# A change to a kernel

A Trainium2 kernel in raw Bass for eight cores. Each change is traced through the code before it is run; then its result is given, and at the end why.

## The kernel

This version passes the check below. Parts that the changes do not touch are left out, as marked.

~~~python
import numpy as np
import ml_dtypes
import concourse.bass as bass
import concourse.mybir as mybir
from concourse.bass_utils import run_bass_kernel_spmd
from contextlib import ExitStack
F32 = mybir.dt.float32
BF16 = mybir.dt.bfloat16
AF = mybir.ActivationFunctionType
ALU = mybir.AluOpType
AX = mybir.AxisListType
bfdt = ml_dtypes.bfloat16
D = 1024
H = 16
NP = H // 2
RANK = 16
MAGIC = 12582912.0
def _host_layout(inp, S):
    f32 = np.float32
    W_uq = np.asarray(inp["L0_attn_W_uq"], f32)
    W_uk = np.asarray(inp["L0_attn_W_uk"], f32)
    b_uq = np.asarray(inp["L0_attn_b_uq"], f32)
# ... lines 23 to 27 left out
    def cat_nope(W, b):
        Wc = np.zeros((W.shape[0], 128 * NP), f32)
        bc = np.zeros((128, NP), f32)
        for p in range(NP):
            Wc[:, 128 * p + 0:128 * p + 48] = W[:, 96 * p:96 * p + 48]
            Wc[:, 128 * p + 64:128 * p + 112] = W[:, 96 * p + 48:96 * p + 96]
            bc[0:48, p] = b[96 * p:96 * p + 48]
            bc[64:112, p] = b[96 * p + 48:96 * p + 96]
        return Wc, bc
    Wq_cat, bq_cat = cat_nope(W_uq, b_uq)
    Wk_cat, bk_cat = cat_nope(W_uk, b_uk)
    def jm(Wr, br):
        Wj = np.zeros((Wr.shape[0], 256), f32)
        bj = np.zeros((128, 2), f32)
        for h in range(16):
            for j in range(8):
                for blk in range(2):
                    Wj[:, 128 * blk + 16 * j + h] = Wr[:, 16 * h + 8 * blk + j]
                    bj[16 * j + h, blk] = br[16 * h + 8 * blk + j]
        return Wj, bj
# ... lines 48 to 78 left out
        a_l=np.asarray(inp["L0_ffn_a"], f32),
    )
SEMS = (
    "ld_small", "ld_buv", "ld_wdkv", "ld_wdq", "ld_wkr", "ld_wk", "ld_wuv", "ld_wq", "ld_tail",
    "ld_ht0", "ld_ht1", "ld_ht2", "ld_ht3", "ld_tabk", "ld_tabq", "st_cq0", "st_cq1", "st_rk",
    "ld_krot", "ld_cq", "st_rqa", "st_rqc",
    "ld_qr0", "ld_qr1", "ld_qr2", "ld_qr3", "ld_qr4", "ld_qr5", "ld_qr6", "ld_qr7",
    "ld_rec", "st_wo", "st_wf", "ld_wj0", "ld_wj1", "st_max", "ld_max",
    "ld_wo0", "ld_wo1", "ld_wo2", "ld_wo3", "ld_wf0", "ld_wf1", "ld_wf2", "ld_wf3", "ld_wfk",
    "ld_x0", "ld_x1", "st_x0", "st_x1", "st_out0", "st_out1",
    "ld_xe0", "ld_xe1", "ld_xe2", "ld_xe3", "st_end",
    "init", "bias_in", "x1b_done", "bias_e",
    "mm_ckv", "mm_cq", "mm_kr", "mm_kn", "mm_v", "s_done", "pv_done", "mm_misc",
    "mm_oe", "tr_e", "mm_ze", "mm_fe",
    "ev_ckv", "ev_cq", "ev_kr", "ev_kn", "exp_done", "ln_act", "x1b_e", "x1t_e", "fin_e", "lnr_e",
    "rope_k", "ev_v", "rope_q", "ev_misc", "den_free", "rec_done", "nrm_done", "ln_dve",
    "wj_free", "wq1", "wqz", "wscl", "add_e", "bn_e", "mv_e", "x1_e", "z_e", "nb_e",
)
def build_program(S):
    NQT = S // 512
    NKC = S // 128
    NSP = S // 512
    NPAIR = NQT * NP
    NG = NPAIR * NKC
    TU = NP * NKC
    LAST = NQT - 1
    nc = bass.Bass("TRN2", target_bir_lowering=False)
    dr = {}
    def din(name, shape, dt=F32):
        dr[name] = nc.dram_tensor(name, list(shape), dt, kind="ExternalInput").ap()
    din("h", (S, D))
# ... lines 110 to 133 left out
    out_d = nc.dram_tensor("out", [S, D], F32, kind="ExternalOutput").ap()
    def scratch(name, shape, dt):
        return nc.dram_tensor(name, list(shape), dt, kind="Internal").ap()
# ... lines 137 to 143 left out
    sbt = nc.alloc_sbuf_tensor
    Ksb = sbt("Ksb", [128, NP * S], BF16)
    Vsb = sbt("Vsb", [128, NKC * 1024], BF16)
    Qsb = sbt("Qsb", [128, NP * 512], BF16)
    Psb = sbt("Psb", [128, 4096], BF16)
    osb = sbt("osb", [128, 2 * NP * 512], BF16)
    wbuf = sbt("wbuf", [128, 8192], BF16)
    X = sbt("X", [128, 2048], F32)
    x1b = sbt("x1b", [128, 1024], BF16)
    wq_sb = sbt("wq_sb", [128, 1024], BF16)
    wqr_sb = sbt("wqr_sb", [128, 256], BF16)
    a_sb = sbt("a_sb", [128, 128], BF16)
    bpad_sb = sbt("bpad_sb", [128, 1024], BF16)
    bo_sb = sbt("bo_sb", [128, 1024], BF16)
    bf_sb = sbt("bf_sb", [128, 1024], BF16)
    ident_sb = sbt("ident_sb", [128, 128], BF16)
    ones_sb = sbt("ones_sb", [128, 32], BF16)
    cq_sb = sbt("cq_sb", [128, 512], BF16)
    cos_sb = sbt("cos_sb", [128, 512], BF16)
    sin_sb = sbt("sin_sb", [128, 512], BF16)
    qra = sbt("qra", [128, 512], BF16)
    qrs = sbt("qrs", [128, 512], BF16)
    qrc = sbt("qrc", [128, 512], BF16)
    rec = sbt("rec", [128, 256], F32)
    rbc = sbt("rbc", [128, 512], F32)
    zb_sb = sbt("zb_sb", [128, 128], BF16)
    bdkv_sb = sbt("bdkv_sb", [128, 1], F32)
    bdq_sb = sbt("bdq_sb", [128, 1], F32)
    bqc_sb = sbt("bqc_sb", [128, NP], F32)
    bkc_sb = sbt("bkc_sb", [128, NP], F32)
    bqr_sb = sbt("bqr_sb", [128, 2], F32)
    bkr_sb = sbt("bkr_sb", [128, 2], F32)
    eps_sb = sbt("eps_sb", [128, 1], F32)
    bns = sbt("bns", [128, 12], F32)
    mv = sbt("mv", [128, 2], F32)
    lnv = sbt("lnv", [128, 1], F32)
    rstd = sbt("rstd", [128, 1], F32)
    gmax = sbt("gmax", [128, 9], F32)
    scl = sbt("scl", [128, 3], F32)
    wjs = sbt("wjs", [128, 4 * 32], F32)
    assert nc.sbuf_bytes_remaining >= 0
    PS = nc.alloc_psum_tensor("PS", [128, 4096], F32)
    PSb = PS.ap().bitcast(BF16)
    def bank(b):
        return PS[:, 512 * b:512 * (b + 1)]
    def Xh(n, half):
        return X[:, 1024 * (n % 2) + 512 * half:1024 * (n % 2) + 512 * (half + 1)]
    def Xt(n):
        return X[:, 1024 * (n % 2):1024 * (n % 2 + 1)]
    def osb_pair(qt, p):
        o = 4096 * (qt % 2) + 512 * p
        return osb[:, o:o + 512]
    def osb_tok(qt, sub, c):
        o = 4096 * (qt % 2) + 512 * c + 128 * sub
        return osb[:, o:o + 128]
    def osb_sub(qt, sub):
        o = 4096 * (qt % 2)
        return osb[:, o:o + 4096].rearrange("p (c t) -> p c t", t=512)[
            :, :, 128 * sub:128 * (sub + 1)]
# ... lines 203 to 214 left out
    XE = [KsbF[:, 4096 + 1024 * i:4096 + 1024 * (i + 1)] for i in range(4)]
# ... lines 216 to 219 left out
    events = []
    def at(tile, t, st):
        events.append((tile * 256 + t, len(events), st))
    for qt in range(LAST):
        T = qt + 1
        ap_t = {}
        t = 10.0
        for sub in range(4):
# ... lines 228 to 233 left out
            at(T, e + 2, ("la", qt, 1, sub))
            at(T, e + 4, ("ap", qt, 1, sub))
            ap_t[sub] = e + 4
            at(T, e + 11.7, ("tr", qt, sub))
        t = 116.0
        for sub in range(4):
            at(T, t, ("z", qt, sub))
            t += 2.7
            for i in range(8):
                at(T, t, ("f", qt, sub, i // 4, i % 4))
                if sub == 3 and i >= 4:
                    at(T, t + 0.1, ("wo", qt, i % 4))
                t += 2.7
            e = t - 2.7
            at(T, e + 2, ("la", qt, 2, sub))
            at(T, e + 4, ("ap", qt, 2, sub))
            ap_t[4 + sub] = e + 4
        for n in range(8):
            at(T, ap_t[n - 2] + 4 if n >= 2 else 1.0 + n, ("xl", qt, 1 + n // 4, n % 4))
    for qt in range(1, NQT):
        T = qt - 1
        at(T, 99.0, ("qr", qt, 0))
        at(T, 101.0, ("qr", qt, 1))
        at(T, 103.0, ("rope", qt))
        for p in range(3):
            at(T, 106.0 + 2.5 * p, ("qp", qt, p))
        for p in range(3, 7):
            at(T, 222.0 + 4 * (p - 3) + (2 if p == 6 else 0), ("qp", qt, p))
        at(T + 1, 4.0, ("qp", qt, 7))
    for j in range(16):
        t = 16 + 7 * j if j < 8 else 96 + 10 * (j - 8)
        at(0, t, ("wj", j))
        at(0, (16 + 7 * (j - 2) if j < 10 else 96 + 10 * (j - 10)) + 2 if j >= 2 else 0.5, ("wl", j))
    at(0, 82, ("ws", 0))
    for c in range(4):
        at(0, 1.0, ("wo", -1, c))
    events.sort()
    bg_at = {}
    misc_no = {}
    n_misc = 0
    for k in range(2):
        misc_no["qr", 0, k] = n_misc
        n_misc += 1
    for p in range(NP):
        misc_no["qp", 0, p] = n_misc
        n_misc += 1
    for tm, _, st in events:
        g = int(tm) // 256 * TU + int((tm % 256) * TU / 256)
        bg_at.setdefault(min(g, NG - 1), []).append(st)
    for g in sorted(bg_at):
        for st in bg_at[g]:
            if st[0] in ("qr", "qp", "tr", "z") or (st[0] in ("o", "f") and st[4] == 3):
                misc_no[st] = n_misc
                n_misc += 1
    def misc_of(st):
        return misc_no[st[:4] + (3,)] if st[0] in ("o", "f") else misc_no[st]
    def ln_no(qt, ph, sub):
        return 8 * qt + 4 * (ph - 1) + sub
    ep_at = {}
    for P in range(NPAIR):
        for k, off in enumerate((1, 1, 1 + max(1, NKC // 5))):
            ep_at.setdefault(min((P + 1) * NKC + off, NG), []).append((P, k))
    with ExitStack() as ctx:
        sem = {n: ctx.enter_context(nc.semaphore(n)) for n in SEMS}
        block = ctx.enter_context(nc.Block())
        ld_ht = [sem["ld_ht%d" % b] for b in range(4)]
        st_cq = (sem["st_cq0"], sem["st_cq1"])
        ld_qr = [sem["ld_qr%d" % p] for p in range(8)]
        ld_wj = (sem["ld_wj0"], sem["ld_wj1"])
        ld_wo = [sem["ld_wo%d" % c] for c in range(4)]
        ld_wf = [sem["ld_wf%d" % c] for c in range(4)]
        ld_x = (sem["ld_x0"], sem["ld_x1"])
        st_x = (sem["st_x0"], sem["st_x1"])
        st_out = (sem["st_out0"], sem["st_out1"])
        ld_xe = [sem["ld_xe%d" % i] for i in range(4)]
        @block.sync
        def _(sp):
            for nm, dst in (("ident", ident_sb), ("bdkv", bdkv_sb), ("bdq", bdq_sb),
                            ("bq_cat", bqc_sb), ("bk_cat", bkc_sb),
                            ("bqr_jm", bqr_sb), ("bkr_jm", bkr_sb)):
                sp.dma_start(out=dst[:, :], in_=dr[nm]).then_inc(sem["ld_small"], 16)
            def tables_k(s):
                if s:
                    sp.wait_ge(sem["rope_k"], 5 * s)
                sp.dma_start(out=kcos, in_=dr["cosT"][:, 512 * s:512 * (s + 1)]
                             ).then_inc(sem["ld_tabk"], 16)
                sp.dma_start(out=ksin, in_=dr["sinT"][:, 512 * s:512 * (s + 1)]
                             ).then_inc(sem["ld_tabk"], 16)
            def q_step(st):
                qt, par = st[1], st[1] % 2
                tau = 512 * qt
                if st[0] == "qr" and st[2] == 0:
                    sp.wait_ge(st_cq[par], 16 * (qt // 2 + 1))
                    if qt:
                        sp.wait_ge(sem["mm_misc"], misc_no["qp", qt - 1, 7] + 1)
                        sp.wait_ge(sem["rope_q"], 5 * qt)
                    sp.dma_start(out=cq_sb[:, :], in_=cq_scr[:, tau:tau + 512]
                                 ).then_inc(sem["ld_cq"], 16)
                    sp.dma_start(out=cos_sb[:, :], in_=dr["cosT"][:, tau:tau + 512]
                                 ).then_inc(sem["ld_tabq"], 16)
                    sp.dma_start(out=sin_sb[:, :], in_=dr["sinT"][:, tau:tau + 512]
                                 ).then_inc(sem["ld_tabq"], 16)
                if st[0] == "rope":
                    sp.wait_ge(sem["ev_misc"], misc_no["qr", qt, 1] + 1)
                    sp.dma_start(out=rotq_scr[128:256, 512 * par:512 * (par + 1)],
                                 in_=qrc[:, :]).then_inc(sem["st_rqc"], 16)
                    sp.wait_ge(sem["rope_q"], 5 * qt + 5)
                    sp.dma_start(out=rotq_scr[0:128, 512 * par:512 * (par + 1)],
                                 in_=qra[:, :]).then_inc(sem["st_rqa"], 16)
                if st[0] == "qp":
                    p = st[2]
                    sp.wait_ge(sem["st_rqc"], 16 * (qt + 1))
                    sp.wait_ge(sem["st_rqa"], 16 * (qt + 1))
                    sp.wait_ge(sem["ev_misc"], misc_no[st] + 1)
                    for r0, hh in ((48, 2 * p), (112, 2 * p + 1)):
                        src = rotq_scr[:, 512 * par:512 * (par + 1)].rearrange(
                            "(b j s) c -> b j s c", b=2, j=8)[:, :, hh:hh + 1, :].rearrange(
                            "b j s c -> (b j s) c")
                        sp.dma_start(out=Qsb[r0:r0 + 16, 512 * p:512 * (p + 1)], in_=src
                                     ).then_inc(ld_qr[p], 16)
            Q0 = [("qr", 0, 0), ("qr", 0, 1), ("rope", 0)] + [("qp", 0, p) for p in range(NP)]
            tables_k(0)
            for s in range(NSP):
                tau = 512 * s
                sp.wait_ge(sem["ev_kr"], 2 * s + 2)
                sp.dma_start(out=rotk_scr[128:256, tau:tau + 512], in_=krc
                             ).then_inc(sem["st_rk"], 16)
                sp.wait_ge(sem["ev_cq"], s + 1)
                sp.dma_start(out=cq_scr[:, tau:tau + 512], in_=cqst[s % 2]
                             ).then_inc(st_cq[s % 2], 16)
                sp.wait_ge(sem["rope_k"], 5 * s + 5)
                sp.dma_start(out=rotk_scr[0:128, tau:tau + 512], in_=kra
                             ).then_inc(sem["st_rk"], 16)
                if s + 1 < NSP:
                    tables_k(s + 1)
                if s == 1:
                    q_step(Q0[0])
                sp.wait_ge(sem["st_rk"], 32 * (s + 1))
                sp.wait_ge(sem["ev_kn"], 8 * (s + 1))
                for r0, odd in ((48, 0), (112, 1)):
                    src = rotk_scr[:, tau:tau + 512].rearrange(
                        "(bj p two) c -> bj p two c", p=NP, two=2)[:, :, odd, :]
                    dst = Ksb[r0:r0 + 16, 0:NP * S].rearrange("r (p c) -> r p c", c=S)[
                        :, :, tau:tau + 512]
                    sp.dma_start(out=dst, in_=src).then_inc(sem["ld_krot"], 16)
                if s == 2:
                    for st in Q0[1:]:
                        q_step(st)
            def ep_step(P, k):
                if k == 1:
                    sp.wait_ge(sem["rec_done"], P + 1)
                    if P:
                        sp.wait_ge(sem["nrm_done"], P)
                    for hh in range(2):
                        for q in range(2):
                            for r in range(2):
                                sp.dma_start(
                                    out=rbc[64 * hh + 32 * r:64 * hh + 32 * (r + 1),
                                            256 * q:256 * (q + 1)],
                                    in_=rec[64 * hh + 32 * q:64 * hh + 32 * (q + 1), :]
                                ).then_inc(sem["ld_rec"], 16)
            def tail_step(st):
                if st[0] == "xl":
                    qt, ph, sub = st[1:]
                    n = ln_no(qt, ph, sub)
                    if n < 2:
                        sp.wait_ge(sem["wqz"], 8)
                    elif (n - 2) % 8 < 4:
                        sp.wait_ge(st_x[n % 2], 16 * (2 * ((n - 2) // 8) + (n - 2) % 4 // 2 + 1))
                        sp.wait_ge(sem["x1b_done"], 4 * ((n - 2) // 8) + (n - 2) % 4 + 1)
                    else:
                        sp.wait_ge(st_out[n % 2], 16 * (2 * ((n - 2) // 8) + (n - 2) % 4 // 2 + 1))
                    if ph == 1:
                        src = dr["h"][512 * qt + 128 * sub:512 * qt + 128 * (sub + 1), :]
                    else:
                        sp.wait_ge(st_x[sub % 2], 16 * (2 * qt + sub // 2 + 1))
                        src = x1_scr[128 * sub:128 * (sub + 1), :]
                    sp.dma_start(out=Xt(n), in_=src).then_inc(ld_x[n % 2], 16)
                if st[0] == "ap":
                    qt, ph, sub = st[1:]
                    n = ln_no(qt, ph, sub)
                    sp.wait_ge(sem["ln_dve"], 4 * n + 4)
                    if ph == 1:
                        sp.dma_start(out=x1_scr[128 * sub:128 * (sub + 1), :], in_=Xt(n)
                                     ).then_inc(st_x[n % 2], 16)
                    else:
                        sp.dma_start(out=out_d[512 * qt + 128 * sub:512 * qt + 128 * (sub + 1), :],
                                     in_=Xt(n)).then_inc(st_out[n % 2], 16)
                if st[0] == "wl":
                    j = st[1]
                    if j >= 10:
                        sp.wait_ge(sem["wqz"], j - 9)
                    elif j >= 2:
                        sp.wait_ge(sem["wj_free"], j - 1)
                    else:
                        sp.wait_ge(sem["mm_kr"], 2 * NSP)
                        sp.wait_ge(sem["mm_cq"], NSP)
                    sp.dma_start(out=Xt(j), in_=dr["W_ffn"][128 * (j % 8):128 * (j % 8 + 1), :]
                                 ).then_inc(ld_wj[j % 2], 16)
                if st[0] == "ws":
                    sp.wait_ge(sem["wscl"], 1)
                    sp.dma_start(out=max_scr[0:1, :], in_=gmax[:, 8:9]).then_inc(sem["st_max"], 16)
                    sp.wait_ge(sem["st_max"], 16)
                    sp.dma_start(out=wjs[:, :], in_=max_scr[0:1, :].partition_broadcast(128)
                                 ).then_inc(sem["ld_max"], 16)
                if st[0] == "wj" and st[1] >= 8:
                    c = st[1] - 8
                    sp.wait_ge(sem["wqz"], c + 1)
                    sp.dma_start(out=wf_p[:, 1024 * c:1024 * (c + 1)], in_=x1b[:, :]
                                 ).then_inc(sem["st_wf"], 16)
            for g in range(NG + 1):
                for P, k in ep_at.get(g, ()):
                    ep_step(P, k)
                for st in bg_at.get(g, ()):
                    if st[0] in ("qr", "qp", "rope"):
                        q_step(st)
                    else:
                        tail_step(st)
                if g == wfk_at:
                    sp.wait_ge(sem["s_done"], wfk_at)
                    for c in range(4):
                        sp.wait_ge(sem["st_wf"], 128)
                        sp.dma_start(out=wfk[:, 2048 * c:2048 * (c + 1)],
                                     in_=wf_p[:, 2048 * c:2048 * (c + 1)]
                                     ).then_inc(sem["ld_wfk"], 16)
                if g == xe_at:
                    sp.wait_ge(sem["s_done"], xe_at)
                    for i in range(4):
                        sp.dma_start(out=XE[i], in_=dr["h"][512 * LAST + 128 * i:
                                                            512 * LAST + 128 * (i + 1), :]
# ... lines 464 to 474 left out
        def _(gp):
            gp.dma_start(out=wdkv_sb, in_=dr["W_dkv"].rearrange("(c p) n -> p c n", p=128)
                         ).then_inc(sem["ld_wdkv"], 16)
            def load_h(s):
                b = s % 4
                if s >= 4:
                    gp.wait_ge(sem["mm_cq"], s - 3)
                if s >= 2:
                    gp.wait_ge(ld_ht[(s - 2) % 4], 32 * ((s - 2) // 4 + 1))
                for k in range(2):
                    gp.dma_start(
                        out=hTb[b][:, 2048 * k:2048 * (k + 1)].rearrange("p (c t) -> p c t", t=512),
                        in_=dr["hT"][512 * k:512 * (k + 1), 512 * s:512 * (s + 1)].rearrange(
                            "(c p) t -> p c t", p=128)).then_inc(ld_ht[b], 16)
# ... lines 489 to 502 left out
            gp.memset(zb_sb[:, :], 0.0).then_inc(sem["init"], 1)
            gp.memset(ones_sb[:, :], 1.0).then_inc(sem["init"], 1)
            for s in range(2, NSP):
                load_h(s)
# ... lines 507 to 511 left out
            for half in range(2):
# ... lines 513 to 515 left out
                ).then_inc(sem["st_wo"], 16)
            gp.wait_ge(sem["rope_k"], 5 * NSP)
            gp.dma_start(out=bo_sb[:, :], in_=dr["b_o"].partition_broadcast(128)
                         ).then_inc(sem["ld_tail"], 16)
            gp.dma_start(out=bf_sb[:, :], in_=dr["b_ffn"].partition_broadcast(128)
                         ).then_inc(sem["ld_tail"], 16)
            def tail_step(st):
                if st[0] == "xl":
                    qt, ph, sub = st[1:]
                    n = ln_no(qt, ph, sub)
                    if n == 0:
                        gp.wait_ge(sem["ld_tail"], 64)
                    gp.wait_ge(ld_x[n % 2], 16 * (n // 2 + 1))
                    gp.tensor_tensor(Xt(n), Xt(n), (bo_sb if ph == 1 else bf_sb)[:, :], op=ALU.add
                                     ).then_inc(sem["bias_in"], 1)
                if st[0] == "ap" and st[2] == 1:
                    qt, ph, sub = st[1:]
                    n = ln_no(qt, ph, sub)
                    gp.wait_ge(sem["ln_dve"], 4 * n + 4)
                    if n == 0:
                        gp.wait_ge(sem["st_wf"], 128)
                    elif sub:
                        gp.wait_ge(sem["mm_misc"], misc_no["tr", qt, sub - 1] + 1)
                    else:
                        gp.wait_ge(sem["mm_misc"], misc_no["tr", qt - 1, 3] + 1)
                    gp.tensor_copy(x1b[:, :], Xt(n)).then_inc(sem["x1b_done"], 1)
                if st[0] == "wo":
                    qt, c = st[1:]
                    if qt < 0:
                        gp.wait_ge(sem["st_wo"], 32)
                        gp.wait_ge(sem["mm_cq"], NSP)
                    else:
                        gp.wait_ge(sem["mm_misc"], misc_no["f", qt, 3, 1, 3] + 1)
                    gp.dma_start(out=wbuf[:, 2048 * c:2048 * (c + 1)],
                                 in_=wo_p[:, 2048 * c:2048 * (c + 1)]).then_inc(ld_wo[c], 16)
                if st[0] == "wf":
                    qt, c = st[1:]
                    gp.wait_ge(sem["st_wf"], 128)
                    gp.wait_ge(sem["mm_misc"], misc_no["o", qt, 3, 1, 3] + 1)
                    gp.dma_start(out=wbuf[:, 2048 * c:2048 * (c + 1)],
                                 in_=wf_p[:, 2048 * c:2048 * (c + 1)]).then_inc(ld_wf[c], 16)
            for g in range(NG):
                for st in bg_at.get(g, ()):
                    tail_step(st)
            gp.wait_ge(sem["pv_done"], NG)
            gp.memset(Vsb[:, 4096:4608], 0.0).then_inc(sem["init"], 1)
            for i in range(4):
                gp.wait_ge(ld_xe[i], 16)
                gp.wait_ge(sem["ld_tail"], 64)
                gp.tensor_tensor(XE[i], XE[i], bo_sb[:, :], op=ALU.add).then_inc(sem["bias_e"], 1)
            for i in range(4):
                gp.wait_ge(sem["x1_e"], i + 1)
                gp.tensor_tensor(XE[i], XE[i], bf_sb[:, :], op=ALU.add).then_inc(sem["bias_e"], 1)
        @block.tensor
        def _(pe):
            def q_step(st):
                qt = st[1]
                n = misc_no[st] if st[0] != "rope" else 0
                if st[0] == "qr":
                    blk = st[2]
                    if blk == 0:
                        pe.wait_ge(sem["ld_cq"], 16 * (qt + 1))
                        if qt == 0:
                            pe.wait_ge(sem["ld_wq"], 32)
                            pe.wait_ge(sem["ev_v"], 24)
                    if n:
                        pe.wait_ge(sem["ev_misc"], n)
                    pe.matmul(bank(7), wqr_sb[:, 128 * blk:128 * (blk + 1)], cq_sb[:, :]
                              ).then_inc(sem["mm_misc"], 1)
                if st[0] == "qp":
                    p = st[2]
                    pe.wait_ge(sem["ev_misc"], n)
                    pe.matmul(bank(7), wq_sb[:, 128 * p:128 * (p + 1)], cq_sb[:, :]
                              ).then_inc(sem["mm_misc"], 1)
            for s in range(NSP):
# ... lines 591 to 623 left out
                if s == 3:
                    pe.wait_ge(sem["ev_misc"], 10)
                for k in range(8):
                    if 8 * s + k >= 2:
# ... lines 628 to 631 left out
                    if 8 * s + k >= 2:
                        pe.wait_ge(sem["ev_v"], 8 * s + k - 1)
                    pe.matmul(bank(6 + half), ckv[:, 128 * i:128 * (i + 1)],
                              wuv_sb[:, 512 * half:512 * (half + 1)]).then_inc(sem["mm_v"], 1)
# ... lines 636 to 640 left out
            def tail_step(st):
                qt = st[1]
                if st[0] == "o":
                    sub, half, c2 = st[2:]
                    if c2 == 0:
                        pe.wait_ge(sem["ev_misc"], misc_of(st))
                    for c in (2 * c2, 2 * c2 + 1):
                        if sub == 0 and half == 0:
                            pe.wait_ge(sem["nrm_done"], NP * qt + c + 1)
                            if c % 2 == 0:
                                pe.wait_ge(ld_wo[c2], 16 * (qt + 1))
                        m = pe.matmul(bank(7), osb_tok(qt, sub, c),
                                      wbuf[:, 1024 * c + 512 * half:1024 * c + 512 * (half + 1)],
                                      start=(c == 0), stop=(c == 7))
                    if c2 == 3:
                        m.then_inc(sem["mm_misc"], 1)
                if st[0] == "tr":
                    sub = st[2]
                    pe.wait_ge(sem["ev_misc"], misc_no[st])
                    pe.wait_ge(sem["x1b_done"], 4 * qt + sub + 1)
                    for c in range(8):
                        t = pe.transpose(PSb[:, 7168 + 128 * c:7168 + 128 * (c + 1)],
                                         x1b[:, 128 * c:128 * (c + 1)], ident_sb[:, :])
                    t.then_inc(sem["mm_misc"], 1)
                if st[0] == "z":
                    sub = st[2]
                    pe.wait_ge(sem["ev_misc"], misc_no[st])
                    if qt == 0 and sub == 0:
                        pe.wait_ge(sem["ld_tail"], 64)
                    for c in range(8):
                        m = pe.matmul(PS[0:16, 3584:3712], a_sb[:, 16 * c:16 * (c + 1)],
                                      osb_tok(qt, sub, c), start=(c == 0), stop=(c == 7))
                    m.then_inc(sem["mm_misc"], 1)
                if st[0] == "f":
                    sub, half, c2 = st[2:]
                    if c2 == 0:
                        pe.wait_ge(sem["ev_misc"], misc_of(st))
                    if sub == 0 and half == 0:
                        pe.wait_ge(ld_wf[c2], 16 * (qt + 1))
                    for c in (2 * c2, 2 * c2 + 1):
                        pe.matmul(bank(7), osb_tok(qt, sub, c),
                                  wbuf[:, 1024 * c + 512 * half:1024 * c + 512 * (half + 1)],
                                  start=(c == 0), stop=False)
                    if c2 == 3:
                        pe.matmul(bank(7), zb_sb[:, :], bpad_sb[:, 512 * half:512 * (half + 1)],
                                  start=False, stop=True).then_inc(sem["mm_misc"], 1)
            def scores(g):
                qt, p, kc = g // TU, (g // NKC) % NP, g % NKC
                b0 = 1024 * (g % 2)
                if g == 0:
                    pe.wait_ge(sem["ev_ckv"], NSP)
                    pe.wait_ge(sem["ev_cq"], NSP)
                    pe.wait_ge(sem["ev_kr"], 2 * NSP)
                    pe.wait_ge(sem["ev_kn"], 8 * NSP)
                    pe.wait_ge(sem["ev_v"], 8 * NSP)
                    pe.wait_ge(sem["ld_krot"], 32 * NSP)
                if g >= 2:
                    pe.wait_ge(sem["exp_done"], g - 1)
                if kc == 0:
                    pe.wait_ge(ld_qr[p], 32 * (qt + 1))
                pe.matmul(PS[:, b0:b0 + 512], Ksb[0:64, S * p + 128 * kc:S * p + 128 * (kc + 1)],
                          Qsb[0:64, 512 * p:512 * (p + 1)], tile_position=(0, 0))
                pe.matmul(PS[:, b0 + 512:b0 + 1024],
                          Ksb[64:128, S * p + 128 * kc:S * p + 128 * (kc + 1)],
                          Qsb[64:128, 512 * p:512 * (p + 1)], tile_position=(64, 0)
                          ).then_inc(sem["s_done"], 1)
            def values(g):
                P, p, kc = g // NKC, (g // NKC) % NP, g % NKC
                first, last = kc == 0, kc == NKC - 1
                b0 = 2048 + 512 * (P % 2)
                p0 = 1024 * (g % 4)
                pe.wait_ge(sem["exp_done"], g + 1)
                if first and P >= 2:
                    pe.wait_ge(sem["nrm_done"], P - 1)
                for hh in range(2):
                    v0 = 1024 * kc + 128 * p + 64 * hh
                    pe.matmul(PS[64 * hh:64 * (hh + 1), b0:b0 + 512], Vsb[:, v0:v0 + 64],
                              Psb[:, p0 + 512 * hh:p0 + 512 * (hh + 1)], start=first, stop=last)
                if g == 0:
                    pe.wait_ge(sem["init"], 3)
                if first and P:
                    pe.wait_ge(sem["den_free"], P)
                for j in range(4):
                    m = pe.matmul(PS[32 * j:32 * (j + 1), 3072:3328], ones_sb[:, :],
                                  Psb[:, p0 + 256 * j:p0 + 256 * (j + 1)], start=first, stop=last)
                m.then_inc(sem["pv_done"], 1)
            for g in range(NG):
                scores(g)
                if g >= 2:
                    values(g - 2)
                for st in bg_at.get(g, ()):
                    if st[0] in ("qr", "qp"):
                        q_step(st)
                    else:
                        tail_step(st)
            values(NG - 2)
            values(NG - 1)
            pe.wait_ge(sem["exp_done"], NG)
            pe.wait_ge(sem["ev_misc"], n_misc)
            for i in range(4):
                for half in range(2):
                    for c in range(8):
                        if i == 0 and half == 0:
                            pe.wait_ge(sem["nrm_done"], NP * LAST + c + 1)
                            if c % 2 == 0:
                                pe.wait_ge(ld_wo[c // 2], 16 * (LAST + 1))
                        m = pe.matmul(bank(2 * i + half), osb_tok(LAST, i, c),
                                      wbuf[:, 1024 * c + 512 * half:1024 * c + 512 * (half + 1)],
                                      start=(c == 0), stop=(c == 7))
                    m.then_inc(sem["mm_oe"], 1)
            def turn(i):
                pe.wait_ge(sem["x1b_e"], i + 1)
                pe.wait_ge(sem["add_e"], 2 * i + 2)
                for c in range(8):
                    t = pe.transpose(PSb[:, 2048 * i + 128 * c:2048 * i + 128 * (c + 1)],
                                     x1be[i][:, 128 * c:128 * (c + 1)], ident_sb[:, :])
                t.then_inc(sem["tr_e"], 1)
            def lora(i):
                b0 = 1024 * i + 512
                pe.wait_ge(sem["x1t_e"], i + 1)
                for c in range(8):
                    m = pe.matmul(PS[0:16, b0:b0 + 128], a_sb[:, 16 * c:16 * (c + 1)],
                                  osb_tok(LAST, i, c), start=(c == 0), stop=(c == 7))
                m.then_inc(sem["mm_ze"], 1)
            def ffn(i):
                if i == 0:
                    pe.wait_ge(sem["ld_wfk"], 64)
                for half in range(2):
# ... lines 769 to 776 left out
                    pe.matmul(bank(2 * i + half), zbe[i], bpad_sb[:, 512 * half:512 * (half + 1)],
                              start=False, stop=True).then_inc(sem["mm_fe"], 1)
            for i in range(5):
                if i < 4:
# ... lines 781 to 785 left out
        def _(act):
# ... lines 787 to 812 left out
            def tail_step(st):
                if st[0] == "la":
                    n = ln_no(*st[1:])
                    act.wait_ge(sem["ln_dve"], 4 * n + 3)
                    act.activation(lnv[:, :], mv[:, 1:2], AF.Ln, bias=eps_sb[:, 0:1]
                                   ).then_inc(sem["ln_act"], 1)
                    act.wait_ge(sem["ln_act"], 2 * n + 1)
                    act.activation(rstd[:, :], lnv[:, :], AF.Exp, scale=-0.5
                                   ).then_inc(sem["ln_act"], 1)
            for g in range(NG):
                act.wait_ge(sem["s_done"], g + 1)
                if g >= 4:
                    act.wait_ge(sem["pv_done"], g - 3)
                if g == 0:
                    act.wait_ge(sem["init"], 3)
# ... lines 828 to 833 left out
            def inv_std(i, ph):
                c0 = 16 * ph
                n = 4 * ph + i
                act.wait_ge(sem["mv_e"], n + 1)
                act.activation(cell[i][:, c0 + 14:c0 + 15], cell[i][:, c0 + 13:c0 + 14], AF.Ln,
                               bias=eps_sb[:, 0:1]).then_inc(sem["lnr_e"], 1)
                act.wait_ge(sem["lnr_e"], 2 * n + 1)
                act.activation(cell[i][:, c0 + 15:c0 + 16], cell[i][:, c0 + 14:c0 + 15], AF.Exp,
                               scale=-0.5).then_inc(sem["lnr_e"], 1)
# ... lines 843 to 863 left out
        def _(dve):
            def rotate(a, sw, cos, sin, name, n0):
                dve.tensor_copy(sw[0:64, :], a[64:128, :]).then_inc(sem[name], 1)
                dve.tensor_copy(sw[64:128, :], a[0:64, :]).then_inc(sem[name], 1)
                dve.wait_ge(sem[name], n0 + 2)
                dve.tensor_tensor(a, a, cos, op=ALU.mult).then_inc(sem[name], 1)
                dve.tensor_tensor(sw, sw, sin, op=ALU.mult).then_inc(sem[name], 1)
                dve.wait_ge(sem[name], n0 + 4)
                dve.tensor_tensor(a, a, sw, op=ALU.add).then_inc(sem[name], 1)
            def q_step(st):
                qt = st[1]
                if st[0] == "qr":
                    blk = st[2]
                    dve.wait_ge(sem["mm_misc"], misc_no[st] + 1)
                    if qt:
                        dve.wait_ge(sem["st_rqc" if blk else "st_rqa"], 16 * qt)
                    if qt == 0 and blk == 0:
                        dve.wait_ge(sem["ld_small"], 16 * 7)
                    dve.tensor_scalar((qrc if blk else qra)[:, :], bank(7), bqr_sb[:, blk:blk + 1],
                                      None, op0=ALU.add).then_inc(sem["ev_misc"], 1)
                if st[0] == "rope":
                    dve.wait_ge(sem["ld_tabq"], 32 * (qt + 1))
                    dve.wait_ge(sem["ev_misc"], misc_no["qr", qt, 0] + 1)
                    if qt:
                        dve.wait_ge(sem["rope_q"], 5 * qt)
                    rotate(qra[:, :], qrs[:, :], cos_sb[:, :], sin_sb[:, :], "rope_q", 5 * qt)
                if st[0] == "qp":
                    p = st[2]
                    dve.wait_ge(sem["mm_misc"], misc_no[st] + 1)
                    if qt:
                        dve.wait_ge(sem["s_done"], ((qt - 1) * NP + p + 1) * NKC)
                    dve.tensor_scalar(Qsb[:, 512 * p:512 * (p + 1)], bank(7), bqc_sb[:, p:p + 1],
                                      None, op0=ALU.add).then_inc(sem["ev_misc"], 1)
            for s in range(NSP):
                dve.wait_ge(sem["ev_kr"], 2 * s + 1)
                dve.wait_ge(sem["ld_tabk"], 32 * (s + 1))
                if s:
                    dve.wait_ge(sem["rope_k"], 5 * s)
                rotate(kra, krs, kcos, ksin, "rope_k", 5 * s)
                if s == 0:
                    dve.wait_ge(sem["ld_buv"], 16)
                for k in range(8):
                    i, half = k // 2, k % 2
                    dve.wait_ge(sem["mm_v"], 8 * s + k + 1)
                    v0 = 1024 * (4 * s + i) + 512 * half
                    dve.tensor_tensor(Vsb[:, v0:v0 + 512], bank(6 + half),
                                      buv_sb[:, 512 * half:512 * (half + 1)], op=ALU.add
                                      ).then_inc(sem["ev_v"], 1)
                if s == 2:
                    q_step(("qr", 0, 0))
                    q_step(("qr", 0, 1))
                    q_step(("rope", 0))
                    for p in range(NP):
                        q_step(("qp", 0, p))
            def ep_step(P, k):
                qt, p = P // NP, P % NP
                if k == 0:
                    dve.wait_ge(sem["pv_done"], (P + 1) * NKC)
                    if P:
                        dve.wait_ge(sem["ld_rec"], 128 * P)
                    dve.tensor_copy(rec[:, :], PS[:, 3072:3328]).then_inc(sem["den_free"], 1)
                    dve.wait_ge(sem["den_free"], P + 1)
                    dve.reciprocal(rec[:, :], rec[:, :]).then_inc(sem["rec_done"], 1)
                if k == 2:
                    dve.wait_ge(sem["ld_rec"], 128 * (P + 1))
                    if qt >= 2 and p == 0:
                        dve.wait_ge(sem["mm_misc"], misc_no["f", qt - 2, 3, 1, 3] + 1)
                    dve.tensor_tensor(osb_pair(qt, p), bank(4 + P % 2), rbc[:, :], op=ALU.mult
                                      ).then_inc(sem["nrm_done"], 1)
            def stats(n, half):
                dve.wait_ge(sem["ln_dve"], 4 * n + half)
                dve.bn_stats(bns[:, 6 * half:6 * (half + 1)], Xh(n, half)).then_inc(sem["ln_dve"], 1)
                if half:
                    dve.wait_ge(sem["ln_dve"], 4 * n + 2)
                    dve.bn_aggr(mv[:, :], bns[:, :]).then_inc(sem["ln_dve"], 1)
            def tail_step(st):
                if st[0] in ("o", "f") and st[4] == 3:
                    qt, sub, half = st[1:4]
                    n = ln_no(qt, 1 if st[0] == "o" else 2, sub)
                    m = misc_of(st)
                    dve.wait_ge(sem["mm_misc"], m + 1)
                    dve.wait_ge(sem["bias_in"], n + 1)
                    dve.tensor_tensor(Xh(n, half), bank(7), Xh(n, half), op=ALU.add
                                      ).then_inc(sem["ev_misc"], 1)
                    dve.wait_ge(sem["ev_misc"], m + 1)
                    stats(n, half)
                if st[0] == "ap":
                    n = ln_no(*st[1:])
                    dve.wait_ge(sem["ln_act"], 2 * n + 2)
                    dve.tensor_scalar(Xt(n), Xt(n), mv[:, 0:1], rstd[:, 0:1], op0=ALU.subtract,
                                      op1=ALU.mult).then_inc(sem["ln_dve"], 1)
                if st[0] == "tr":
                    qt, sub = st[1:]
                    dve.wait_ge(sem["mm_misc"], misc_no[st] + 1)
                    dve.tensor_copy(osb_sub(qt, sub),
                                    PSb[:, 7168:8192].rearrange("p (c t) -> p c t", t=128)
                                    ).then_inc(sem["ev_misc"], 1)
                if st[0] == "z":
                    qt, sub = st[1:]
                    dve.wait_ge(sem["mm_misc"], misc_no[st] + 1)
                    if qt == 0 and sub == 0:
                        dve.wait_ge(sem["init"], 3)
                    dve.tensor_copy(zb_sb[0:16, :], PS[0:16, 3584:3712]).then_inc(sem["ev_misc"], 1)
                if st[0] == "wj":
                    j = st[1]
                    dve.wait_ge(ld_wj[j % 2], 16 * (j // 2 + 1))
                    if j < 8:
                        dve.tensor_reduce(gmax[:, j:j + 1], Xt(j), axis=AX.X, op=ALU.max,
                                          apply_absolute_value=True).then_inc(sem["wj_free"], 1)
                    if j == 7:
                        dve.wait_ge(sem["wj_free"], 8)
                        dve.tensor_reduce(gmax[:, 8:9], gmax[:, 0:8], axis=AX.X, op=ALU.max
                                          ).then_inc(sem["wscl"], 1)
                    if j >= 8:
                        dve.wait_ge(sem["wscl"], 4)
                        dve.tensor_scalar(Xt(j), Xt(j), scl[:, 2:3], MAGIC, op0=ALU.mult,
                                          op1=ALU.add).then_inc(sem["wq1"], 1)
                        dve.wait_ge(sem["wq1"], j - 7)
                        if j == 8:
                            dve.wait_ge(st_cq[0], 16 * ((NSP + 1) // 2))
                            dve.wait_ge(st_cq[1], 16 * (NSP // 2))
                        else:
                            dve.wait_ge(sem["st_wf"], 16 * (j - 8))
                        dve.tensor_scalar(x1b[:, :], Xt(j), MAGIC, scl[:, 1:2], op0=ALU.subtract,
                                          op1=ALU.mult).then_inc(sem["wqz"], 1)
                if st[0] == "ws":
                    dve.wait_ge(sem["ld_max"], 16)
                    dve.tensor_reduce(scl[:, 0:1], wjs[:, :], axis=AX.X, op=ALU.max
                                      ).then_inc(sem["wscl"], 1)
                    dve.wait_ge(sem["wscl"], 2)
                    dve.tensor_scalar(scl[:, 1:2], scl[:, 0:1], float(np.float32(1.0 / 7.0)), None,
                                      op0=ALU.mult).then_inc(sem["wscl"], 1)
                    dve.wait_ge(sem["wscl"], 3)
                    dve.reciprocal(scl[:, 2:3], scl[:, 1:2]).then_inc(sem["wscl"], 1)
            for g in range(NG + 1):
                for P, k in ep_at.get(g, ()):
# ... lines 1000 to 1006 left out
            def add_stats(i, ph):
                c0 = 16 * ph
                for half in range(2):
                    n = 8 * ph + 2 * i + half
                    hs = slice(512 * half, 512 * (half + 1))
                    dve.wait_ge(sem["mm_fe" if ph else "mm_oe"], 2 * i + half + 1)
                    dve.wait_ge(sem["bias_e"], 4 * ph + i + 1)
                    dve.tensor_tensor(XE[i][:, hs], bank(2 * i + half), XE[i][:, hs], op=ALU.add
# ... lines 1015 to 1022 left out
            def neg_mean(i, ph):
                c0 = 16 * ph
                n = 4 * ph + i
                dve.wait_ge(sem["lnr_e"], 2 * n + 2)
                dve.wait_ge(sem["mv_e"], n + 1)
                dve.tensor_scalar(cell[i][:, c0 + 14:c0 + 15], cell[i][:, c0 + 12:c0 + 13],
                                  cell[i][:, c0 + 15:c0 + 16], -1.0, op0=ALU.mult, op1=ALU.mult
                                  ).then_inc(sem["nb_e"], 1)
            def norm1(i):
                dve.wait_ge(sem["x1b_e"], i + 1)
                dve.tensor_scalar(XE[i], XE[i], cell[i][:, 12:13], cell[i][:, 15:16],
                                  op0=ALU.subtract, op1=ALU.mult).then_inc(sem["x1_e"], 1)
            def z_copy(i):
                dve.wait_ge(sem["mm_ze"], i + 1)
                if i == 0:
                    dve.wait_ge(sem["init"], 4)
                dve.tensor_copy(zbe[i][0:16, :], PS[0:16, 1024 * i + 512:1024 * i + 640]
                                ).then_inc(sem["z_e"], 1)
# ... lines 1041 to 1060 left out
def kernel(**inputs):
    h_all = np.asarray(inputs["L0_attn_h"], np.float32)
    B, S, _ = h_all.shape
# ... lines 1064 to 1076 left out
~~~

## The check

Each version is built for the chip and then run in the instruction-level simulator with its race detector on. The run must end, and the outputs must be finite and agree with the reference within bounds. A version can fail by a data race, a semaphore race, a deadlock, NaN or inf, wrong values, a read of memory that it has not written, or a refusal by the build. The simulator fills memory that was never written with NaN and refuses most reads of bytes that still belong to an earlier tile.

## Change 1, to the kernel above

~~~diff
--- before.py
+++ after.py
@@ -91,7 +91,7 @@
     "mm_ckv", "mm_cq", "mm_kr", "mm_kn", "mm_v", "s_done", "pv_done", "mm_misc",
     "mm_oe", "tr_e", "mm_ze", "mm_fe",
     "ev_ckv", "ev_cq", "ev_kr", "ev_kn", "exp_done", "ln_act", "x1b_e", "x1t_e", "fin_e", "lnr_e",
-    "rope_k", "ev_v", "rope_q", "ev_misc", "den_free", "rec_done", "nrm_done", "ln_dve",
+    "rope_k", "ev_v", "rope_q", "ev_misc", "pv_free", "rec_done", "nrm_done", "ln_dve",
     "wj_free", "wq1", "wqz", "wscl", "add_e", "bn_e", "mv_e", "x1_e", "z_e", "nb_e",
 )
 def build_program(S):
@@ -166,6 +166,7 @@
     qrc = sbt("qrc", [128, 512], BF16)
     rec = sbt("rec", [128, 256], F32)
     rbc = sbt("rbc", [128, 512], F32)
+    xs = sbt("xs", [128, 512], F32)
     zb_sb = sbt("zb_sb", [128, 128], BF16)
     bdkv_sb = sbt("bdkv_sb", [128, 1], F32)
     bdq_sb = sbt("bdq_sb", [128, 1], F32)
@@ -252,6 +253,7 @@
             at(T, ap_t[n - 2] + 4 if n >= 2 else 1.0 + n, ("xl", qt, 1 + n // 4, n % 4))
     for qt in range(1, NQT):
         T = qt - 1
+        at(T, 70.0, ("ql", qt))
         at(T, 99.0, ("qr", qt, 0))
         at(T, 101.0, ("qr", qt, 1))
         at(T, 103.0, ("rope", qt))
@@ -289,9 +291,12 @@
         return misc_no[st[:4] + (3,)] if st[0] in ("o", "f") else misc_no[st]
     def ln_no(qt, ph, sub):
         return 8 * qt + 4 * (ph - 1) + sub
+    values_at = {g: [] for g in range(NG + 1)}
+    for u in range(NG):
+        values_at[min(u + (3 if u % NKC == 0 and u else 2), NG)].append(u)
     ep_at = {}
     for P in range(NPAIR):
-        for k, off in enumerate((1, 1, 1 + max(1, NKC // 5))):
+        for k, off in enumerate((1, 2, 3, 3, 3 + max(1, NKC // 5))):
             ep_at.setdefault(min((P + 1) * NKC + off, NG), []).append((P, k))
     with ExitStack() as ctx:
         sem = {n: ctx.enter_context(nc.semaphore(n)) for n in SEMS}
@@ -322,7 +327,7 @@
             def q_step(st):
                 qt, par = st[1], st[1] % 2
                 tau = 512 * qt
-                if st[0] == "qr" and st[2] == 0:
+                if st[0] == "ql":
                     sp.wait_ge(st_cq[par], 16 * (qt // 2 + 1))
                     if qt:
                         sp.wait_ge(sem["mm_misc"], misc_no["qp", qt - 1, 7] + 1)
@@ -351,7 +356,7 @@
                             "b j s c -> (b j s) c")
                         sp.dma_start(out=Qsb[r0:r0 + 16, 512 * p:512 * (p + 1)], in_=src
                                      ).then_inc(ld_qr[p], 16)
-            Q0 = [("qr", 0, 0), ("qr", 0, 1), ("rope", 0)] + [("qp", 0, p) for p in range(NP)]
+            Q0 = [("ql", 0), ("rope", 0)] + [("qp", 0, p) for p in range(NP)]
             tables_k(0)
             for s in range(NSP):
                 tau = 512 * s
@@ -380,8 +385,8 @@
                     for st in Q0[1:]:
                         q_step(st)
             def ep_step(P, k):
-                if k == 1:
-                    sp.wait_ge(sem["rec_done"], P + 1)
+                if k == 3:
+                    sp.wait_ge(sem["rec_done"], 2 * (P + 1))
                     if P:
                         sp.wait_ge(sem["nrm_done"], P)
                     for hh in range(2):
@@ -445,7 +450,7 @@
                 for P, k in ep_at.get(g, ()):
                     ep_step(P, k)
                 for st in bg_at.get(g, ()):
-                    if st[0] in ("qr", "qp", "rope"):
+                    if st[0] in ("ql", "qp", "rope"):
                         q_step(st)
                     else:
                         tail_step(st)
@@ -698,43 +703,58 @@
                     pe.wait_ge(sem["exp_done"], g - 1)
                 if kc == 0:
                     pe.wait_ge(ld_qr[p], 32 * (qt + 1))
-                pe.matmul(PS[:, b0:b0 + 512], Ksb[0:64, S * p + 128 * kc:S * p + 128 * (kc + 1)],
-                          Qsb[0:64, 512 * p:512 * (p + 1)], tile_position=(0, 0))
-                pe.matmul(PS[:, b0 + 512:b0 + 1024],
-                          Ksb[64:128, S * p + 128 * kc:S * p + 128 * (kc + 1)],
-                          Qsb[64:128, 512 * p:512 * (p + 1)], tile_position=(64, 0)
-                          ).then_inc(sem["s_done"], 1)
+                for hh in range(2):
+                    rows = slice(64 * hh, 64 * (hh + 1))
+                    for j in range(4):
+                        k0 = S * p + 128 * kc + 32 * j
+                        m = pe.matmul(PS[32 * j:32 * (j + 1), b0 + 512 * hh:b0 + 512 * (hh + 1)],
+                                      Ksb[rows, k0:k0 + 32], Qsb[rows, 512 * p:512 * (p + 1)],
+                                      tile_position=(64 * hh, 32 * j))
+                m.then_inc(sem["s_done"], 1)
             def values(g):
                 P, p, kc = g // NKC, (g // NKC) % NP, g % NKC
                 first, last = kc == 0, kc == NKC - 1
-                b0 = 2048 + 512 * (P % 2)
                 p0 = 1024 * (g % 4)
                 pe.wait_ge(sem["exp_done"], g + 1)
-                if first and P >= 2:
-                    pe.wait_ge(sem["nrm_done"], P - 1)
-                for hh in range(2):
-                    v0 = 1024 * kc + 128 * p + 64 * hh
-                    pe.matmul(PS[64 * hh:64 * (hh + 1), b0:b0 + 512], Vsb[:, v0:v0 + 64],
-                              Psb[:, p0 + 512 * hh:p0 + 512 * (hh + 1)], start=first, stop=last)
+                def value(lo):
+                    rows = slice(0, 64) if lo else slice(64, 128)
+                    b0 = 2048 if lo else 2560
+                    for j in range(4):
+                        v0 = 1024 * kc + 128 * p + 32 * j
+                        pe.matmul(PS[32 * j:32 * (j + 1), b0:b0 + 512], Vsb[rows, v0:v0 + 32],
+                                  Psb[rows, p0 + 512 * (j // 2):p0 + 512 * (j // 2 + 1)],
+                                  start=first, stop=last, tile_position=(rows.start, 32 * j))
+                def total(lo):
+                    rows = slice(0, 64) if lo else slice(64, 128)
+                    for j in range(4):
+                        m = pe.matmul(PS[32 * j:32 * (j + 1), 3072:3328], ones_sb[rows, :],
+                                      Psb[rows, p0 + 256 * j:p0 + 256 * (j + 1)],
+                                      start=first and not lo, stop=last and lo,
+                                      tile_position=(rows.start, 32 * j))
+                    return m
+                if first and P:
+                    pe.wait_ge(sem["pv_free"], 3 * P - 2)
+                value(True)
                 if g == 0:
                     pe.wait_ge(sem["init"], 3)
                 if first and P:
-                    pe.wait_ge(sem["den_free"], P)
-                for j in range(4):
-                    m = pe.matmul(PS[32 * j:32 * (j + 1), 3072:3328], ones_sb[:, :],
-                                  Psb[:, p0 + 256 * j:p0 + 256 * (j + 1)], start=first, stop=last)
-                m.then_inc(sem["pv_done"], 1)
+                    pe.wait_ge(sem["pv_free"], 3 * P - 1)
+                total(False)
+                if first and P:
+                    pe.wait_ge(sem["pv_free"], 3 * P)
+                value(False)
+                total(True).then_inc(sem["pv_done"], 1)
             for g in range(NG):
                 scores(g)
-                if g >= 2:
-                    values(g - 2)
+                for u in values_at[g]:
+                    values(u)
                 for st in bg_at.get(g, ()):
                     if st[0] in ("qr", "qp"):
                         q_step(st)
                     else:
                         tail_step(st)
-            values(NG - 2)
-            values(NG - 1)
+            for u in values_at[NG]:
+                values(u)
             pe.wait_ge(sem["exp_done"], NG)
             pe.wait_ge(sem["ev_misc"], n_misc)
             for i in range(4):
@@ -920,15 +940,25 @@
                 if k == 0:
                     dve.wait_ge(sem["pv_done"], (P + 1) * NKC)
                     if P:
+                        dve.wait_ge(sem["nrm_done"], P)
+                    dve.tensor_copy(xs[:, :], bank(4)).then_inc(sem["pv_free"], 1)
+                    if P:
                         dve.wait_ge(sem["ld_rec"], 128 * P)
-                    dve.tensor_copy(rec[:, :], PS[:, 3072:3328]).then_inc(sem["den_free"], 1)
-                    dve.wait_ge(sem["den_free"], P + 1)
-                    dve.reciprocal(rec[:, :], rec[:, :]).then_inc(sem["rec_done"], 1)
-                if k == 2:
+                    dve.tensor_copy(rec[:, :], PS[:, 3072:3328]).then_inc(sem["pv_free"], 1)
+                    dve.wait_ge(sem["pv_free"], 3 * P + 1)
+                    dve.tensor_tensor(xs[:, :], bank(5), xs[:, :], op=ALU.add
+                                      ).then_inc(sem["pv_free"], 1)
+                if k in (1, 2):
+                    if k == 1:
+                        dve.wait_ge(sem["pv_free"], 3 * P + 2)
+                    cols = slice(128 * (k - 1), 128 * k)
+                    dve.reciprocal(rec[:, cols], rec[:, cols]).then_inc(sem["rec_done"], 1)
+                if k == 4:
                     dve.wait_ge(sem["ld_rec"], 128 * (P + 1))
+                    dve.wait_ge(sem["pv_free"], 3 * P + 3)
                     if qt >= 2 and p == 0:
                         dve.wait_ge(sem["mm_misc"], misc_no["f", qt - 2, 3, 1, 3] + 1)
-                    dve.tensor_tensor(osb_pair(qt, p), bank(4 + P % 2), rbc[:, :], op=ALU.mult
+                    dve.tensor_tensor(osb_pair(qt, p), xs[:, :], rbc[:, :], op=ALU.mult
                                       ).then_inc(sem["nrm_done"], 1)
             def stats(n, half):
                 dve.wait_ge(sem["ln_dve"], 4 * n + half)
~~~

### Trace

1. Hunks in order.
 - `SEMS`: `den_free` becomes `pv_free`.
 - New SBUF tensor `xs` [128, 512] F32.
 - New event `("ql", qt)` at 70.0.
 - `values_at` delays the first chunk of each later pair. `ep_at` has five steps at offsets 1, 2, 3, 3, 3+max(1, NKC//5).
 - SP: the cq/cos/sin loads move from `qr` 0 to `ql`; `Q0` and the dispatch follow. The `rec` broadcast is now k=3, on `rec_done` 2(P+1).
 - PE: scores split into eight 64x32 tiles (banks 0-3). Values split into row halves: bank 4 (rows 0-63), bank 5 (rows 64-127). Denominators stay in bank 6.
 - DVE: k=0 drains banks 4, 6, 5; k=1, 2 take reciprocals of half of `rec`; k=4 multiplies `xs` by `rbc`.

2. Space. `s == 3` waits and `s >= 4` in `load_h` permit S=4096. Ksb and Vsb are then 65536 bytes each, 131072 together. Qsb, Psb, osb, wbuf, X take 57344. x1b, wq_sb, wqr_sb, a_sb, bpad_sb, bo_sb, bf_sb, ident and ones take 11328. The six 1024-byte tensors take 6144, and rec, rbc, zb take 3328. The small tensors padded to 32 bytes take 992. The sum is 210208, and `xs` makes 212256. The Trainium skill gives about 208 KiB usable on trn2, so about 600 bytes remain. It fits, though an unseen reservation would matter. At S=2048 there is ample space.

3. Score arithmetic. At j=3, kc=0, hh=1, keys 96..127 go to partitions 96..127 of bank b0+1, with K rows 64..127. This is the old layout. Contraction is 64, output 32 partitions, `tile_position=(64, 96)` matches operand and output starts. hh=0 writes only bank 0 or 2 and hh=1 only bank 1 or 3, so no two row tiles share a bank. `s_done` sits on the last of eight; matmuls start and complete in program order by the Trainium skill (TensorE), so it covers all eight.

4. Value arithmetic. For j=2, `v0 = 1024*kc+128*p+64` is head 1's first column, and the moving columns are `p0+512..p0+1024`, head 1. Output is partitions 64..95. Old code used 64 columns per head, so j=0,1 and j=2,3 cover the same. Bank 4 sums keys 0..63, bank 5 keys 64..127; the DVE add gives the full sum. Each bank has its own `start=first`, in four separate quadrants.

5. Denominator group. Does a second start erase the first half? `total(False)` runs first and has `start=first and not lo`, true at kc=0. `total(True)` has start false and adds. Both write quadrant j, columns 3072:3328, so the bits are set. `stop` comes on the last `total(True)`. The sum is over 128 keys.

6. Can row tiles 0 and 64 write bank 6 at once? That would be the collision the PSUM page of the Trainium skill warns of. Order is value(True) row 0 bank 4, total(False) row 64 bank 6, value(False) row 64 bank 5, total(True) row 0 bank 6. For quadrant 3, value(False) j=3 uses the same array tile as total(False) j=3 and follows it. total(True) j=3 is issued after three further total matmuls. The next total(False) follows four value(True) matmuls on row 0, 512 columns each, also when two chunks share one g. The interleaving separates them. Banks 4 and 5 each see one row tile only.

7. `pv_free` counts. Pair P adds 3P+1 (bank 4 copied), 3P+2 (denominators copied), 3P+3 (bank 5 added), all on DVE. For P=1, PE waits 1 before bank 4, 2 before bank 6, 3 before bank 5. P=0 waits nothing, and the last pair P waits 3P-2, 3P-1, 3P. Thus PE on bank 4 may overlap DVE on 6 or 5, different banks. Each wait covers exactly its reader.

8. DVE chain. `xs` is rewritten after `nrm_done` >= P, which covers the previous k=4 read. `rec` is rewritten after `ld_rec` 128P. The add waits 3P+1 for `xs`; k=1 waits 3P+2 for `rec`, which holds for k=2 as well; k=4 waits 3P+3. SP reads `rec` after 2(P+1) reciprocals, both halves. `rbc` is rewritten after `nrm_done` P. The add has only one PSUM input, bank 5, with `xs` in SBUF. The multiply has two SBUF inputs both starting at partition 0, so no quadrant mismatch.

9. Psb slots and deadlock. With NKC=16, u=16 is placed at g=19 with u=17, in that order. exp(19) needs `pv_done` 16, produced by values(15) at g=17. exp(20) needs 17, values(16) at g=19; scores(19) before it needs only exp(17). values(17) needs exp_done 18, and exp(17) needs only values(13). No cycle. DVE k=0 at g=17 needs values(15), issued there; PE's `pv_free` waits come at g=19. At the end u=NG-2 and NG-1 both fall in `values_at[NG]`, and every k of the last pair falls at NG in order.

10. Does the later normalisation block PE? k=4 is at offset 6 (NKC=16) or 9 (NKC=32). PE's `o` steps start from t=10; their exact spacing is in left-out lines. Even if PE waits on `nrm_done` there, the DVE k=0 it depends on needs, of its own pair, only values issued by offset 1, and k=3 on SP needs, of its own pair, only DVE k=1, k=2; their other waits are on the pair before. DVE steps before offset 6 or 9 are those whose PE parts precede the `o` waits. It closes.

11. `ql`. At T=qt-1, t=70, it waits for `("qp", qt-1, 7)`, placed at t=4 of that same tile (in the prologue for qt=1), and for `rope_q` 5*qt. Those cover every reader of cq, cos and sin. PE `qr` at 99 still waits `ld_cq`. GpSimd and PE tail steps match nothing for `ql`. The SP `qr` now falls in its `tail_step`, matching nothing. `misc_no` ignores `ql`, so counts stand. In the prologue `Q0[0]` loads at s=1, and `Q0[1:]` starts with rope as needed. The DVE dispatch is left out.

12. Ending. PE reuses banks 4, 5, 6 for i=2, 3 after waiting `nrm_done` for all pairs, issued on DVE after every drain. GpSimd clears Vsb only after `pv_done` NG, which the final total(True) signals after both value halves. No stale name `den_free` remains in the printed lines.

13. Weighing. No failing path appears. The riskiest access is the shared bank 6 from two row tiles, closed by the four value(False) matmuls between them and by per-quadrant output. Remaining doubt lies in the narrow space margin and the builder's acceptance of 64x32 tiles. The forecast is a pass.

Verdict before the run: it passes the check (chance of passing: 82 in 100).

### Result

The version failed with a data race.

~~~text
PsumBankConflict: PSUM bank conflict (core 0): PE WRITE(PS) and the earlier PE WRITE(PS) both use PSUM bank 6, partitions 0-31, and nothing orders them: the earlier instruction is PE instruction #423 and engine PE is only synchronized with PE instructions through #402. PSUM collision: two Tensor Engine matmuls from different row tiles (stationary operands at SBUF partitions 64 and 0, tiling mode 64x32) write the same PSUM bank quadrant (partitions 0-31 and 0-31) without ordering. The PE array runs different row tiles of one tiling mode concurrently; on trn2 this is NRT error 1004 (PSUM_COLLISION) at 4 or more fp32 columns per matmul and silently wrong sums at 1-2 columns.
Prior Instruction I-2591 :  PE Matmult out=[dt.float32@PS_set+3072:[[4096, 32], [1, 256]]] in=[dt.bfloat16@Psb_set+262144:[[4096, 64], [1, 256]], dt.bfloat16@ones_sb_set+2048:[[32, 64], [1, 32]]] start_tensor_calc=True stop_tensor_calc=False tile_size=(64, 32) tile_position=(64, 0) 
Current Instruction I-2599 :  PE Matmult out=[dt.float32@PS_set+3072:[[4096, 32], [1, 256]]] in=[dt.bfloat16@Psb_set:[[4096, 64], [1, 256]], dt.bfloat16@ones_sb_set:[[32, 64], [1, 32]]] start_tensor_calc=False stop_tensor_calc=False tile_size=(64, 32) tile_position=(0, 0) 
Prior Instruction Traceback:
  File 
~~~

## Trying a fix

The message names two PE writes of bank 6, partitions 0-31, from row tiles 64 and 0 in 64x32 mode. Prior I-2591 reads Psb at 262144 = 64*4096 and ones_sb at 2048 = 64*32, with start true: `total(False)`, j=0, first chunk. Current I-2599 reads both from partition 0 with start false: `total(True)`, j=0. Step 6 took issue order and the `value(False)` matmuls between them for ordering, but PE is synchronized only through #402, and the prior write is #423. The change's row split in `total` set this off. The same gap lies between one chunk's `total(True)` and the next chunk's `total(False)`. Both crossings need a completion wait. Two banks would also separate the halves, but none is free. The traceback is cut.

~~~diff
--- before.py
+++ after.py
@@ -92,5 +92,5 @@
     "mm_oe", "tr_e", "mm_ze", "mm_fe",
     "ev_ckv", "ev_cq", "ev_kr", "ev_kn", "exp_done", "ln_act", "x1b_e", "x1t_e", "fin_e", "lnr_e",
-    "rope_k", "ev_v", "rope_q", "ev_misc", "pv_free", "rec_done", "nrm_done", "ln_dve",
+    "rope_k", "ev_v", "rope_q", "ev_misc", "pv_free", "rec_done", "nrm_done", "ln_dve", "den_hi",
     "wj_free", "wq1", "wqz", "wscl", "add_e", "bn_e", "mv_e", "x1_e", "z_e", "nb_e",
 )
@@ -740,8 +740,11 @@
                 if first and P:
                     pe.wait_ge(sem["pv_free"], 3 * P - 1)
-                total(False)
+                if g:
+                    pe.wait_ge(sem["pv_done"], g)
+                total(False).then_inc(sem["den_hi"], 1)
                 if first and P:
                     pe.wait_ge(sem["pv_free"], 3 * P)
                 value(False)
+                pe.wait_ge(sem["den_hi"], g + 1)
                 total(True).then_inc(sem["pv_done"], 1)
             for g in range(NG):
~~~

`den_hi` reaches g+1 only when the upper-row totals of chunk g are complete, and `pv_done` reaches g when the lower-row totals of chunk g-1 are. Chunks are issued in ascending order, so both counts are exact and each wait looks back at PE work already issued; no cycle arises. One semaphore is added and no memory. Banks 4 and 5 keep one row tile each. The remaining risk is a second fault hidden by the first, perhaps in the moved loads or the drain. Chance of passing: 86 in 100.

The patched version passed the check.

The run confirms that the two waits order every crossing of row tiles in bank 6 and that no second fault was hidden; the patched version was not run on a chip. The patch cures the fault and keeps both row splits. "The same gap" exists only within a pair: at a later pair's first chunk, `pv_free` at 3P-1 already follows the earlier `total(True)`, so the `pv_done` wait is redundant there.

## Why change 1 failed

Rule: from the message and the Trainium skill's PSUM page, different row tiles of one tiling mode may not write one bank × quadrant at once, and software must synchronize them. Queue order is no such ordering. Before the change, `ones_sb[:, :]` contracted all 128 rows, so the denominator writes of bank 6 came from one row tile and queue order was enough.

On a chip, the skill reports error 1004 at 4 or more columns for overlapping writes; these have 256. Whether this pair overlaps in time was not run.

The trace in hindsight. Step 6 is the false step. It asked the right question and closed it with "The interleaving separates them". It assumed that four intervening matmuls, and sharing an array tile for j=3, end the earlier write before the later begins. The in-order completion cited in step 3 does not replace the missing wait either. Step 6's claim about the shared array tile also says nothing of row tile 64 against row tile 0, which is the pair in question. Its sentence on the next `total(False)` is false in the same way within a pair. At a later pair's first chunk the order does hold, but through `pv_free`, not through the `value(True)` matmuls.

Step 13 repeated the error by calling bank 6 closed "by per-quadrant output": both halves write the same quadrant for each j.

Step 5's accumulation arithmetic stands only if the two writes are ordered, which the patched version supplies. Step 4's use of banks 4 and 5, one row tile each, is supported by the patched version keeping it. In step 2, the size S=4096 was inferred, not printed. Step 3 writes "bank b0+1" although `b0` is a column offset; the bank meant is `b0 // 512 + 1`, and the slip did not bear on the result.

To carry over. When matmuls run on different row tiles, as after a full-height matmul is split, list every PSUM bank and quadrant each row tile writes; where two row tiles of one tiling mode share one, look for a semaphore wait that follows the earlier write's completion, directly or through another engine, or an explicit drain between them, since intervening matmuls do not count.
